# A change to a kernel

A Trainium2 kernel in raw Bass. Each change is traced through the code before it is run; then its result is given, and at the end why.

## The inputs

From the reference program:

~~~python
kernel_name = 'mk_adj_ffn_d1_adj_r2_3ab2ab'
~~~

The reference program's inputs, by name, type and shape:

~~~text
x: float32 [1354, 256]
adj: float32 [1354, 1354]
L0_gnn_weight: float32 [256, 256]
L0_gnn_bias: float32 [256]
L0_ffn_router_w: float32 [256, 8]
L0_ffn_router_b: float32 [8]
L0_ffn_w1: float32 [8, 256, 512]
L0_ffn_b1: float32 [8, 512]
L0_ffn_wg: float32 [8, 512, 512]
L0_ffn_bg: float32 [8, 512]
L0_ffn_wv: float32 [8, 512, 512]
L0_ffn_bv: float32 [8, 512]
L0_ffn_w2: float32 [8, 512, 256]
L0_ffn_b2: float32 [8, 256]
~~~

## The kernel

This version passes the check below. Parts that the changes do not touch are left out, as marked.

~~~python
from contextlib import ExitStack
import concourse.bass as bass
from concourse import mybir
F32 = mybir.dt.float32
F16 = mybir.dt.float16
I32 = mybir.dt.int32
U32 = mybir.dt.uint32
ALU = mybir.AluOpType
ACT = mybir.ActivationFunctionType
AX = mybir.AxisListType.X
EPS = 1e-5
P = 128
S_ADJ = 1024.0
S_W = 64.0
S_X = 2.0
def gnn_moe(nc, x, adj, gnn_w, gnn_b, router_w, router_b, w1, b1, wg, bg, wv, bv, w2, b2, out, rows_dram):
    N, D = x.shape
    E, _, H = w1.shape
    NT = -(-N // P)
    KD, KH = D // P, H // P
    ROW = D + E
    MAXT = (2 * N + E * P) // P
    LIN = MAXT + NT + 3
    C_W1, C_WG, C_WV, C_W2 = 0, KD * H, KD * H + KH * H, KD * H + 2 * KH * H
    C_END = C_W2 + KH * D
    HALF = C_WV
    PIECE = 1024
    assert C_END == 2 * HALF and HALF % PIECE == 0
    PIECES = C_END // PIECE
    CONV0 = 3
    SH = S_X * S_W
    SV = SH * S_W
    H_SB = 4.0 * S_X * S_W
    D_SC = S_ADJ ** -0.5
    OUT_STORES = 16 * NT
    X_PARTS = [(0, 4), (4, N // P)]
    def rows(t):
        return min(P, N - t * P)
    ctx = ExitStack()
    with ctx:
        def sb(name, shape, dt=F32):
            return ctx.enter_context(nc.sbuf_tensor(name, shape, dt))
        def sem(name):
            return ctx.enter_context(nc.semaphore(name))
        bank = [ctx.enter_context(nc.psum_tensor(f"bank{i}", [P, 512], F32)) for i in range(8)]
        ident = sb("ident", [P, P])
        before = sb("before", [P, P], F16)
        ones = sb("ones", [P, P], F16)
# ... lines 49 to 52 left out
        spare = sb("spare", [P, 1])
# ... lines 54 to 94 left out
        seen = sb("seen", [P, NT + 1, E], F16)
# ... lines 96 to 107 left out
        tiles = sb("tiles", [1, E])
        tiles_below = sb("tiles_below", [1, E, E])
        first = sb("first", [1, E])
        skip = sb("skip", [1, E - 1])
        passed = xn1[0:1].rearrange("p s d -> p (s d)")[:, 0:LIN * (E - 1)].rearrange("p (t e) -> p t e", e=E - 1)
        column = sb("column", [1, LIN])
        table = sb("table", [1, 3 * E + 1], I32)
        columns = sb("columns", [1, LIN], I32)
        grid = sb("grid", [P, E * NT])
        is_pad = sb("is_pad", [P, E * NT])
        src = sb("src", [P, E * NT], U32)
        dst = sb("dst", [P, E * NT], U32)
        dst_of = sb("dst_of", [P, LIN], U32)
        w_hi = sb("w_hi", [P, 2, C_END], F16)
        w_lo = sb("w_lo", [P, 2, C_END], F16)
        src_i = sb("src_i", [P, 1], U32)
        dst_i = sb("dst_i", [P, 1], U32)
        gates = sb("gates", [P, LIN, E])
# ... lines 126 to 128 left out
        def view(n, dt=F16):
            w = n * (2 if dt == F32 else 1)
            v = arena[:, used[0]:used[0] + w]
            used[0] += w
            return v.bitcast(F32) if dt == F32 else v
# ... lines 134 to 137 left out
        silu = view(KH * P, F32).rearrange("p (k n) -> p k n", k=KH)
        gated = view(KH * P, F32).rearrange("p (k n) -> p k n", k=KH)
        y_sb = view(D, F32)
        xg = view(ROW, F32)
        gT_hi = view(KH * P).rearrange("p (k n) -> p k n", k=KH)
        gT_lo = view(KH * P).rearrange("p (k n) -> p k n", k=KH)
        x_in = [sem(f"x_in{n}") for n in range(3)]
# ... lines 145 to 150 left out
        consts = sem("consts")
# ... lines 152 to 182 left out
        mask_ready = sem("mask_ready")
        gate_ready = sem("gate_ready")
        rank_psum = sem("rank_psum")
        at_ready = sem("at_ready")
        list_psum = sem("list_psum")
        count_psum = sem("count_psum")
        table_ready = sem("table_ready")
        src_ready = sem("src_ready")
        dst_ready = sem("dst_ready")
        w_zero = sem("w_zero")
        chain = sem("chain")
        w_hi_ready = sem("w_hi_ready")
        w_ready = sem("w_ready")
        first_copied = sem("first_copied")
        src_copied = sem("src_copied")
        dst_kept = sem("dst_kept")
        dst_copied = sem("dst_copied")
        gathered = sem("gathered")
        xg_free = sem("xg_free")
        xT_psum = sem("xT_psum")
        xhi_ready = sem("xhi_ready")
        x_ready = sem("x_ready")
# ... lines 205 to 211 left out
        gated_ready = sem("gated_ready")
# ... lines 213 to 217 left out
        def expert_columns(buf, slot):
            v = buf[:, slot]
            return (v[:, C_W1:C_WG].rearrange("p (k n) -> p k n", k=KD), v[:, C_WG:C_WV].rearrange("p (k n) -> p k n", k=KH),
                    v[:, C_WV:C_W2].rearrange("p (k n) -> p k n", k=KH), v[:, C_W2:C_END].rearrange("p (k n) -> p k n", k=KH))
        def table_at(eng, column, least, most):
            return eng.value_load(table[0:1, bass.ds(column, 1)], min_val=least, max_val=most)
        def expert_pair(eng, pair):
            first_tile = table_at(eng, 2 * pair, 0, MAXT)
            n = [table_at(eng, 2 * pair + (E + slot), 1, NT) for slot in range(2)]
            split_by = [table_at(eng, 2 * pair + (2 * E + slot), 0, MAXT + 2) for slot in range(2)]
            second_tile = nc.s_assert_within(first_tile + n[0], 1, MAXT,
                                             skip_runtime_bounds_check_because="all tiles together are MAXT at most")
            return [(0, 2 * pair, (2 * pair + (E - 1)) % E, first_tile, n[0], split_by[0]),
                    (1, 2 * pair + 1, 2 * pair, second_tile, n[1], split_by[1])]
        @block.sync
        def _(sp):
            for j in range(NT):
                r = rows(j)
                if j >= 4:
                    sp.wait_ge(adj_ready, j - 3)
                sp.dma_start(adj_stage[j % 4][0:r, :], adj[j * P:j * P + r, :]).then_inc(adj_in[j % 4], 16)
            def load_weights(e, g):
                if g == 0:
                    parts = ((w1, C_W1, C_WG), (wg, C_WG, C_WV))
                else:
                    parts = ((wv, C_WV, C_W2), (w2, C_W2, C_END))
                for src, a, b in parts:
                    v = src[bass.ds(e, 1)].rearrange("e (k p) n -> p (e k) n", p=P)
                    sp.dma_start(stage[:, a:b].rearrange("p (k n) -> p k n", k=v.shape[1]), v).then_inc(stage_in[g], 16)
            sp.wait_ge(adj_ready, NT)
            for g in range(2):
                load_weights(0, g)
            for t in range(NT):
                r = rows(t)
                sp.wait_ge(x1_ready, t + 1)
                sp.dma_start(out[t * P:t * P + r, :], x_sb[0:r, t, :]).then_inc(out_written, 16)
                sp.wait_ge(gate_ready, t + 1)
                sp.dma_start(rows_dram[t * P:t * P + r, :], row[0:r, t % 4, :]).then_inc(row_out[t % 4], 16)
            with sp.Fori(1, E) as e:
                for g in range(2):
                    sp.wait_ge(w_ready, 2 * e + (g - 1))
                    load_weights(e, g)
        @block.gpsimd
        def _(pool):
            pool.memset(ident[:], 0.0).then_inc(consts, 1)
            pool.memset(ones[:], 1.0).then_inc(consts, 1)
            pool.memset(eps[:], EPS).then_inc(consts, 1)
            pool.memset(minus_half[:], -0.5).then_inc(consts, 1)
            pool.iota(iota_p[:], [[1, P]], base=0, channel_multiplier=0, allow_small_or_imprecise_dtypes=True).then_inc(consts, 1)
            pool.iota(iota_s[:], [[1, E * NT]], base=0, channel_multiplier=0, allow_small_or_imprecise_dtypes=True).then_inc(consts, 1)
            pool.iota(iota_e[:], [[0, 2], [1, E]], base=0, channel_multiplier=0, allow_small_or_imprecise_dtypes=True).then_inc(consts, 1)
            pool.iota(token1[:], [[P, NT]], base=1, channel_multiplier=1, allow_small_or_imprecise_dtypes=True).then_inc(consts, 1)
            pool.iota(spare[:], [[1, 1]], base=N + 1, channel_multiplier=1, allow_small_or_imprecise_dtypes=True).then_inc(consts, 1)
            pool.memset(below[:], 1.0).then_inc(consts, 1)
            pool.iota(tile_no[:], [[1, LIN]], base=0, channel_multiplier=0, allow_small_or_imprecise_dtypes=True).then_inc(consts, 1)
            pool.wait_ge(consts, 11)
            pool.affine_select(out=ident[:], in_=ident[:], compare_op=ALU.not_equal, fill=1.0, base=0,
                               pattern=[[-1, P]], channel_multiplier=1).then_inc(consts, 1)
            pool.affine_select(out=before[:], in_=ones[:], compare_op=ALU.is_gt, fill=0.0, base=0,
                               pattern=[[1, P]], channel_multiplier=-1).then_inc(consts, 1)
            pool.affine_select(out=below[:], in_=below[:], compare_op=ALU.is_gt, fill=0.0, base=0,
                               pattern=[[1, E], [-1, E]], channel_multiplier=0).then_inc(consts, 1)
            pool.wait_ge(mv_ready, 1)
            pool.tensor_tensor(rstd1[:], mv[:, :, 1], eps[:], ALU.add).then_inc(eps_added, 1)
            pool.wait_ge(eps_added, 1)
            pool.tensor_tensor(rstd1[:], rstd1[:], minus_half[:], ALU.pow).then_inc(rstd1_ready, 1)
            pool.wait_ge(small_in, SMALL)
            for t in range(NT):
                r = rows(t)
                pool.wait_ge(xn1_ready, t + 1)
                pool.tensor_tensor(x_sb[0:r, t, :], x_sb[0:r, t, :], gnn_b_sb[0:r, :], ALU.add).then_inc(xb_ready, 1)
            for w in (w_hi, w_lo):
                pool.memset(w[:, 1, C_W2:C_END].bitcast(F32), 0.0).then_inc(w_zero, 1)
            pool.memset(gates[:, 0, :], 0.0).then_inc(w_zero, 1)
            pool.iota(dst_of[:, 0:1], [[1, 1]], base=N, channel_multiplier=1).then_inc(w_zero, 1)
# ... lines 293 to 307 left out
                                                 w_hi[:, 0, b:b + PIECE // 2], ALU.subtract)
                    if (a + PIECE) % HALF == 0:
                        ins.then_inc(w_ready, 1)
            def gather(c, copied, kept, tile, count):
                pool.tensor_copy(src_i[:], src[:, bass.ds(c, 1)]).then_inc(copied, 1)
                pool.tensor_copy(dst_of[:, bass.ds(tile + 1, 1)], dst[:, bass.ds(c, 1)]).then_inc(kept, 1)
                pool.wait_ge(table_ready, 1)
                pool.wait_ge(copied, count)
                pool.indirect_dma_start(out=xg, out_offset=None, in_=rows_dram,
                                        in_offset=bass.IndirectOffsetOnAxis(ap=src_i[:, 0:1], axis=0)).then_inc(gathered, 16)
            def add_rows(tile1):
                pool.wait_ge(y_ready, tile1 + 1)
                pool.wait_ge(dst_kept, tile1 + 1)
                pool.wait_ge(summed, 16 * tile1 + 16)
                pool.tensor_copy(dst_i[:], dst_of[:, bass.ds(tile1, 1)]).then_inc(dst_copied, 1)
                pool.wait_ge(table_ready, 1)
                pool.wait_ge(dst_copied, tile1 + 1)
                pool.indirect_dma_start(out=out, out_offset=bass.IndirectOffsetOnAxis(ap=dst_i[:, 0:1], axis=0),
                                        in_=y_out[:], in_offset=None, compute_op=ALU.add).then_inc(summed, 16)
            pool.wait_ge(table_ready, 2)
            total = table_at(pool, 3 * E, E, MAXT)
            c0 = pool.value_load(columns[0:1, 0:1], min_val=0, max_val=E * NT - 1)
            pool.wait_ge(src_ready, 1)
            pool.wait_ge(dst_ready, 1)
            pool.wait_ge(w_zero, 4)
            for s in range(4):
                pool.wait_ge(row_out[s], 16 * len(range(s, NT, 4)))
            gather(c0, first_copied, dst_kept, 0, 1)
            pool.wait_ge(out_written, OUT_STORES)
            with pool.Fori(0, total) as i:
                c = pool.value_load(columns[0:1, bass.ds(i + 1, 1)], min_val=0, max_val=E * NT - 1)
                pool.wait_ge(xg_free, i + 1)
                gather(c, src_copied, dst_kept, i + 1, i + 1)
                add_rows(i)
            add_rows(total)
            pool.wait_ge(summed, 16 * total + 32)
            pool.wait_ge(gathered, 16 * total + 16)
        @block.scalar
        def _(act):
            full = (N // P) * P
# ... lines 348 to 355 left out
                act.dma_start(bias_rows[n * E * KH:(n + 1) * E * KH, :], b.rearrange("e (k p) -> (e k) p", p=P)).then_inc(small_in, 16)
            act.dma_start(b2_sb[:], b2.rearrange("e d -> (e d)").partition_broadcast(P).rearrange("p (e d) -> p e d", e=E)).then_inc(small_in, 16)
            act.wait_ge(small_in, SMALL)
            act.wait_ge(consts, 14)
            act.activation(gnn_w_hi[:], gnn_w_sb[:], ACT.Copy, scale=S_W).then_inc(gnn_w_scaled, 1)
            def adj_hi(j):
                r = rows(j)
                act.wait_ge(adj_in[j % 4], 16 * (j // 4 + 1))
                act.activation(adj_split[0:r, 0, j, :], adj_stage[j % 4][0:r, :], ACT.Copy, scale=S_ADJ).then_inc(adj_hi_ready, 1)
            def h_copy(t):
                r = rows(t)
                act.wait_ge(h_psum, t + 1)
                act.activation(h_sb[0:r, t, :], bank[t % 2][0:r, 0:D], ACT.Copy, scale=H_SB / SH).then_inc(h_ready, 1)
# ... lines 369 to 384 left out
            def weights_hi(slot, g, piece):
                a = g * HALF + piece * PIECE
                return act.activation(w_hi[:, slot, a:a + PIECE], stage[:, a:a + PIECE], ACT.Copy, scale=S_W)
            def xT2_copy(t):
                r, s = rows(t), t % 2
                act.wait_ge(xT2_psum, t + 1)
                act.activation(xnT2[:, s, :, 0:r], bank[2][:, 0:KD * P].rearrange("p (k n) -> p k n", k=KD)[:, :, 0:r],
                               ACT.Copy).then_inc(xT2_ready, 1)
            def exps(t):
                r, s = rows(t), t % 2
                act.wait_ge(negm_ready, t + 1)
                act.activation(ex[0:r, s, :], sc[0:r, s, :], ACT.Exp, bias=neg_m[0:r, s:s + 1],
                               accum_out=esum[0:r, s:s + 1]).then_inc(exp_ready, 1)
# ... lines 398 to 409 left out
            def x_hi(i):
                act.wait_ge(xT_psum, i + 1)
                act.activation(xT_hi, bank[7][:, 0:KD * P].rearrange("p (k n) -> p k n", k=KD), ACT.Copy,
                               scale=S_X).then_inc(xhi_ready, 1)
            def weights_hi_group(e, slot, g):
                act.wait_ge(stage_in[g], 32 * e + 64)
                for piece in range(HALF // PIECE):
                    weights_hi(slot, g, piece).then_inc(w_hi_ready, 1)
            def scaled_y(i, e):
                act.wait_ge(table_ready, 1)
                act.wait_ge(y_sb_ready, i + 1)
                act.wait_ge(summed, 16 * i + 16)
                act.activation(y_out[:], y_sb, ACT.Copy, scale=gates[:, bass.ds(i, 1), bass.ds(e, 1)]).then_inc(y_ready, 1)
            def hidden(i, slot):
                for half in range(2):
                    act.wait_ge(hid_psum, 2 * i + (half + 1))
                    for m in (2 * half, 2 * half + 1):
                        ins = act.activation(hT_hi[:, m, :], bank[half][:, (m % 2) * P:(m % 2 + 1) * P], ACT.Identity,
                                             bias=bias_of[:, slot, 0, m:m + 1])
                    ins.then_inc(hid_hi, 1)
                x_hi(i + 1)
            def gated_units(i, slot):
                for f in range(KH + 1):
                    if f < KH:
                        act.wait_ge(gv_psum, KH * i + (f + 1))
                        act.activation(silu[:, f, :], bank[2 + f][:, 0:P], ACT.Silu, scale=1.0 / SV,
                                       bias=bias_of[:, slot, 1, f:f + 1]).then_inc(silu_ready, 1)
                    if f >= 1:
                        act.wait_ge(gated_f32, KH * i + f)
                        act.activation(gT_hi[:, f - 1, :], gated[:, f - 1, :], ACT.Copy,
                                       scale=1.0 / SV).then_inc(gated_hi, 1)
# ... lines 441 to 459 left out
                        with act.If(split_by > 0):
                            weights_hi_group(e, 1 - slot, 1)
                        act.nop()
            scaled_y(table_at(act, 3 * E, E, MAXT), E - 1)
        @block.vector
        def _(dve):
            links = [0]
            def mark(ins):
                links[0] += 1
                ins.then_inc(chain, 1)
                return links[0]
            def after(marked):
                dve.wait_ge(chain, marked)
            dve.memset(y_out[:], 0.0).then_inc(zero_ready, 1)
# ... lines 474 to 492 left out
            def xT1_lo(t):
                r = rows(t)
                dve.wait_ge(xT1_hi, t + 1)
                dve.scalar_tensor_tensor(out=xnT1[:, 1, :, t * P:t * P + r],
                                         in0=bank[2 + t % 2][:, 0:KD * P].rearrange("p (k n) -> p k n", k=KD)[:, :, 0:r],
                                         scalar=S_X, in1=xnT1[:, 0, :, t * P:t * P + r],
                                         op0=ALU.mult, op1=ALU.subtract).then_inc(xT1_ready, 1)
# ... lines 500 to 530 left out
            def weights_lo(slot, g, piece):
                a = g * HALF + piece * PIECE
                return dve.scalar_tensor_tensor(out=w_lo[:, slot, a:a + PIECE], in0=stage[:, a:a + PIECE], scalar=S_W,
                                                in1=w_hi[:, slot, a:a + PIECE], op0=ALU.mult, op1=ALU.subtract)
            def residual(t):
                r, s = rows(t), t % 2
                dve.wait_ge(agg_psum, t + 1)
                dve.wait_ge(xb_ready, t + 1)
                dve.scalar_tensor_tensor(out=x_sb[0:r, t, :], in0=bank[s][0:r, 0:D], scalar=dinv_out[0:r, t:t + 1],
                                         in1=x_sb[0:r, t, :], op0=ALU.mult, op1=ALU.add).then_inc(x1_ready, 1)
            def normalise(t):
                r, s = rows(t), t % 2
                dve.wait_ge(rstd2_ready, t + 1)
                if t >= 4:
                    dve.wait_ge(row_out[t % 4], 16 * (t // 4))
                dve.tensor_scalar(row[0:r, t % 4, 0:D], x_sb[0:r, t, :], mv2[0:r, s, 0:1], rstd2[0:r, s:s + 1],
                                  ALU.subtract, ALU.mult).then_inc(xn2_ready, 1)
            def token_tiles(n, c, p):
# ... lines 549 to 602 left out
                if p >= 0:
                    dve.tensor_scalar(at_p[0:rp, sp_, 1, :], iota_p[0:rp, :], slot_p[0:rp, 1:2], None, ALU.is_equal)
                    for k in range(2):
                        ins = dve.tensor_scalar(at_c[0:rp, sp_, k, :], iota_s[0:rp, :], slot_c[0:rp, k:k + 1],
                                                token1[0:rp, p:p + 1], ALU.is_equal, ALU.mult)
                    ins.then_inc(at_ready, 1)
                if c >= 0:
                    after(c6)
                    dve.scalar_tensor_tensor(out=row[0:rc, c % 4, D:ROW], in0=ex[0:rc, sc_, :], scalar=erec[0:rc, sc_:sc_ + 1],
                                             in1=mask[0:rc, c, :], op0=ALU.mult, op1=ALU.mult).then_inc(gate_ready, 1)
            dve.wait_ge(small_in, SMALL)
            dve.wait_ge(consts, 14)
            for t in range(NT):
                token_tiles(t, t - 2, t - 3)
                normalise(t)
            token_tiles(None, NT - 2, NT - 3)
            token_tiles(None, NT - 1, NT - 2)
            dve.wait_ge(count_psum, 1)
            a1 = mark(dve.tensor_scalar(cnt_i[:], bank[4][0:1, 0:E], float(P - 1), None, ALU.add))
            after(a1)
            a1 = mark(dve.tensor_scalar(cnt_q[:], cnt_i[:], 7, None, ALU.logical_shift_right))
            after(a1)
            a1 = mark(dve.tensor_scalar(tiles[:], cnt_q[:], 1.0, None, ALU.max))
            after(a1)
            a1 = mark(dve.tensor_tensor(tiles_below[:], below[:], tiles[:].unsqueeze(1).to_broadcast([1, E, E]), ALU.mult))
            dve.tensor_copy(table[:, E:2 * E], tiles[:])
            dve.tensor_scalar(skip[:], tiles[:, 0:E - 1], -1.0, float(NT), ALU.mult, ALU.add)
            dve.memset(table[:, 3 * E - 1:3 * E], 0)
            after(a1)
            a1 = mark(dve.tensor_reduce(first[:], tiles_below[:], AX, ALU.add))
            after(a1)
            dve.tensor_copy(table[:, 0:E], first[:])
            dve.tensor_scalar(table[:, 2 * E:3 * E - 1], first[:, 0:E - 1], 2.0, None, ALU.add)
            dve.tensor_tensor(table[:, 3 * E:3 * E + 1], first[:, E - 1:E], tiles[:, E - 1:E], ALU.add).then_inc(table_ready, 1)
            a1 = mark(dve.tensor_tensor(passed, tile_no[:].unsqueeze(2).to_broadcast([1, LIN, E - 1]),
                                        first[:, 1:E].unsqueeze(1).to_broadcast([1, LIN, E - 1]), ALU.is_ge))
            after(a1)
            a1 = mark(dve.tensor_tensor(passed, passed, skip[:].unsqueeze(1).to_broadcast([1, LIN, E - 1]), ALU.mult))
            after(a1)
            a1 = mark(dve.tensor_reduce(column[:], passed, AX, ALU.add))
            after(a1)
            a1 = mark(dve.tensor_tensor(column[:], column[:], tile_no[:], ALU.add))
            after(a1)
            dve.tensor_scalar(columns[:], column[:], float(E * NT - 1), None, ALU.min).then_inc(table_ready, 1)
            token_tiles(None, -1, NT - 1)
            dve.wait_ge(list_psum, NT)
            a1 = mark(dve.tensor_copy(grid[:], bank[5][:, 0:E * NT]))
            for f in range(KH):
                dve.memset(gT_hi[:, f, :], 0.0)
                dve.memset(gT_lo[:, f, :], 0.0).then_inc(gated_ready, 1)
            after(a1)
            dve.tensor_scalar(src[:], grid[:], -1.0, 0.0, ALU.add, ALU.max).then_inc(src_ready, 1)
            a1 = mark(dve.tensor_scalar(is_pad[:], grid[:], 0.0, spare[:, 0:1], ALU.is_equal, ALU.mult))
            after(a1)
            dve.scalar_tensor_tensor(out=dst[:], in0=grid[:], scalar=-1.0, in1=is_pad[:], op0=ALU.add, op1=ALU.add).then_inc(dst_ready, 1)
            def x_lo(i):
                dve.wait_ge(xhi_ready, i + 1)
                dve.scalar_tensor_tensor(out=xT_lo, in0=bank[7][:, 0:KD * P].rearrange("p (k n) -> p k n", k=KD), scalar=S_X,
                                         in1=xT_hi, op0=ALU.mult, op1=ALU.subtract).then_inc(x_ready, 1)
                dve.tensor_copy(gates[:, bass.ds(i + 1, 1), :], xg[:, D:ROW].unsqueeze(1)).then_inc(xg_free, 1)
            def weights_lo_group(e, slot, g):
                n = HALF // PIECE
                if g == 0:
                    after_e = nc.s_assert_within(e + 1, 1, E - 1, skip_runtime_bounds_check_because="it runs where an expert follows")
                    dve.tensor_copy(bias_of[:, slot], biases[:, :, bass.ds(after_e, 1), :].rearrange("p b e k -> p b (e k)"))
                for piece in range(n):
                    dve.wait_ge(w_hi_ready, 2 * n * e + (2 * n + g * n + piece + 1))
                    ins = weights_lo(slot, g, piece)
                ins.then_inc(w_ready, 1)
            def finish_y(i, e):
                dve.wait_ge(y_psum, i + 1)
                dve.scalar_tensor_tensor(out=y_sb, in0=bank[6][:, 0:D], scalar=1.0 / S_W,
                                         in1=b2_sb[:, bass.ds(e, 1), :].rearrange("p e d -> p (e d)"),
                                         op0=ALU.mult, op1=ALU.add).then_inc(y_sb_ready, 1)
            def hidden(i, slot, e_before):
                for half in range(2):
                    dve.wait_ge(hid_hi, 2 * i + (half + 1))
                    for m in (2 * half, 2 * half + 1):
                        ins = dve.scalar_tensor_tensor(out=hT_lo[:, m, :], in0=bank[half][:, (m % 2) * P:(m % 2 + 1) * P],
                                                       scalar=bias_of[:, slot, 0, m:m + 1], in1=hT_hi[:, m, :],
                                                       op0=ALU.add, op1=ALU.subtract)
                    ins.then_inc(hid_ready, 1)
                x_lo(i + 1)
                finish_y(i, e_before)
            def gated_units(i, slot):
                for f in range(KH + 1):
                    if f < KH:
                        dve.wait_ge(silu_ready, KH * i + (f + 1))
                        dve.scalar_tensor_tensor(out=gated[:, f, :], in0=bank[2 + f][:, P:2 * P], scalar=bias_of[:, slot, 2, f:f + 1],
                                                 in1=silu[:, f, :], op0=ALU.add, op1=ALU.mult).then_inc(gated_f32, 1)
                    if f >= 1:
                        dve.wait_ge(gated_hi, KH * i + f)
                        dve.scalar_tensor_tensor(out=gT_lo[:, f - 1, :], in0=gated[:, f - 1, :], scalar=1.0 / SV,
                                                 in1=gT_hi[:, f - 1, :], op0=ALU.mult, op1=ALU.subtract).then_inc(gated_ready, 1)
            dve.wait_ge(gathered, 16)
            x_lo(0)
            with dve.Fori(0, E // 2) as pair:
                for slot, e, e_before, t0, n, split_by in expert_pair(dve, pair):
# ... lines 701 to 712 left out
                        with dve.If(split_by > 0):
                            weights_lo_group(e, 1 - slot, 1)
                        dve.nop()
            finish_y(table_at(dve, 3 * E, E, MAXT), E - 1)
        @block.tensor
        def _(pe):
            def three(o, a_hi, a_lo, b_hi, b_lo, start, stop):
                pe.matmul(o, a_hi, b_hi, start=start, stop=False, skip_group_check=True)
                pe.matmul(o, a_hi, b_lo, start=False, stop=False, skip_group_check=True)
                return pe.matmul(o, a_lo, b_hi, start=False, stop=stop, skip_group_check=True)
            pe.wait_ge(consts, 14)
            pe.wait_ge(small_in, SMALL)
            nb = 3 * E * KH
            pe.transpose(bank[7][:, 0:nb], bias_rows[:, :], ident[0:nb, 0:nb]).then_inc(bias_T, 1)
            def xT1(t):
                r = rows(t)
                pe.wait_ge(xn1_ready, t + 1)
                if t >= 2:
                    pe.wait_ge(xT1_ready, t - 1)
                for k in range(KD):
                    ins = pe.transpose(bank[2 + t % 2][:, k * P:k * P + r], xn1[0:r, t % 2, k * P:(k + 1) * P], ident[0:r, 0:r])
                ins.then_inc(xT1_psum, 1)
            def h_rows(t):
                r = rows(t)
                pe.wait_ge(xT1_ready, t + 1)
                if t == 0:
                    pe.wait_ge(dve_consts, 1)
                if t >= 2:
                    pe.wait_ge(h_ready, t - 1)
                for k in range(KD):
                    ins = three(bank[t % 2][0:r, 0:D], xnT1[:, 0, k, t * P:t * P + r], xnT1[:, 1, k, t * P:t * P + r],
                                gnn_w_hi[:, k, :], gnn_w_lo[:, k, :], k == 0, k == KD - 1)
                ins.then_inc(h_psum, 1)
            def degrees(j):
                rj = rows(j)
                pe.wait_ge(adj_ready, j + 1)
                for t in range(NT):
                    r = rows(t)
                    for part in range(2):
                        ins = pe.matmul(bank[6][0:r, t:t + 1], adj_split[0:rj, part, j, t * P:t * P + r], ones[0:rj, 0:1],
                                        start=(j == 0 and t == 0 and part == 0), stop=(j == NT - 1 and part == 1), skip_group_check=True)
                return ins
# ... lines 755 to 774 left out
            def xT2(t):
                r, s = rows(t), t % 2
                pe.wait_ge(xn2_ready, t + 1)
                if t >= 1:
                    pe.wait_ge(xT2_ready, t)
                for k in range(KD):
                    ins = pe.transpose(bank[2][:, k * P:k * P + r], row[0:r, t % 4, k * P:(k + 1) * P], ident[0:r, 0:r])
                ins.then_inc(xT2_psum, 1)
            def score(t):
                r, s = rows(t), t % 2
                pe.wait_ge(xT2_ready, t + 1)
                if t >= 1:
                    pe.wait_ge(negm_ready, t)
                for k in range(KD):
                    ins = pe.matmul(bank[3][0:r, 0:E], xnT2[:, s, k, 0:r], router_w_sb[:, k, :], start=(k == 0), stop=(k == KD - 1))
                ins.then_inc(score_psum, 1)
            def ranks(t):
                r = rows(t)
                pe.wait_ge(mask_ready, t + 1)
                if 1 <= t < NT - 1:
                    pe.wait_ge(at_ready, t)
                pe.matmul(bank[4][0:r, 0:E], before[0:r, 0:r], mask[0:r, t, :], start=True, stop=False)
                pe.matmul(bank[4][0:r, 0:E], ones[:, 0:r], seen[:, t, :], start=False, stop=True).then_inc(rank_psum, 1)
            def listing(t):
                r, s = rows(t), t % 2
                pe.wait_ge(at_ready, t + 1)
                for k in range(2):
                    ins = pe.matmul(bank[5][:, 0:E * NT], at_p[0:r, s, k, :], at_c[0:r, s, k, :],
                                    start=(t == 0 and k == 0), stop=(t == NT - 1 and k == 1), skip_group_check=True)
                ins.then_inc(list_psum, 1)
            for t in range(NT + 2):
                if t < NT:
# ... lines 807 to 819 left out
            score(NT - 1)
            ranks(NT - 2)
            listing(NT - 3)
            pe.wait_ge(mask_ready, NT)
            pe.wait_ge(at_ready, NT - 1)
            pe.matmul(bank[4][:, 0:E], ones[:, :], seen[:, NT, :], start=True, stop=True).then_inc(count_psum, 1)
            pe.wait_ge(table_ready, 1)
            ranks(NT - 1)
            listing(NT - 2)
            listing(NT - 1)
            def xT(i):
                pe.wait_ge(gathered, 16 * i + 16)
                for k in range(KD):
                    ins = pe.transpose(bank[7][:, k * P:(k + 1) * P], xg[:, k * P:(k + 1) * P], ident[:, :])
                ins.then_inc(xT_psum, 1)
            pe.wait_ge(bias_ready, 1)
            pe.wait_ge(w_zero, 4)
            xT(0)
            def output_layer(i, slot):
                w2_h, w2_l = expert_columns(w_hi, slot)[3], expert_columns(w_lo, slot)[3]
                for f in range(KH):
                    pe.wait_ge(gated_ready, KH * i + (f + 1))
                    ins = three(bank[6][:, 0:D], gT_hi[:, f, :], gT_lo[:, f, :], w2_h[:, f, :], w2_l[:, f, :],
                                f == 0, f == KH - 1)
                ins.then_inc(y_psum, 1)
            def expert_tile(i, e, slot, slot_before):
                w1_h, wg_h, wv_h, _ = expert_columns(w_hi, slot)
                w1_l, wg_l, wv_l, _ = expert_columns(w_lo, slot)
                pe.wait_ge(w_ready, 2 * e + 2)
                pe.wait_ge(x_ready, i + 1)
                for half in range(2):
                    for m in (2 * half, 2 * half + 1):
                        for k in range(KD):
                            c = slice(m * P, (m + 1) * P)
                            ins = three(bank[half][:, (m % 2) * P:(m % 2 + 1) * P], w1_h[:, k, c], w1_l[:, k, c],
                                        xT_hi[:, k, :], xT_lo[:, k, :], m % 2 == 0 and k == 0, k == KD - 1)
                    ins.then_inc(hid_psum, 1)
                xT(i + 1)
                output_layer(i, slot_before)
                def gate_value(f, k):
                    c = slice(f * P, (f + 1) * P)
                    three(bank[2 + f][:, 0:P], wg_h[:, k, c], wg_l[:, k, c], hT_hi[:, k, :], hT_lo[:, k, :], k == 0, k == KH - 1)
                    return three(bank[2 + f][:, P:2 * P], wv_h[:, k, c], wv_l[:, k, c], hT_hi[:, k, :], hT_lo[:, k, :],
                                 False, k == KH - 1)
                pe.wait_ge(hid_ready, 2 * i + 1)
                for k in range(2):
                    for f in range(KH):
                        gate_value(f, k)
                pe.wait_ge(hid_ready, 2 * i + 2)
                for f in range(KH):
                    for k in range(2, KH):
                        ins = gate_value(f, k)
                    ins.then_inc(gv_psum, 1)
# ... lines 873 to 876 left out
                        with pe.Fori(t0 + 1, t0 + n) as i:
                            expert_tile(i, e, slot, slot)
                        pe.nop()
            output_layer(table_at(pe, 3 * E, E, MAXT), (E - 1) % 2)
SMALL = 16 * 8
_INS = ["x", "adj", "L0_gnn_weight", "L0_gnn_bias", "L0_ffn_router_w", "L0_ffn_router_b", "L0_ffn_w1", "L0_ffn_b1",
        "L0_ffn_wg", "L0_ffn_bg", "L0_ffn_wv", "L0_ffn_bv", "L0_ffn_w2", "L0_ffn_b2"]
def kernel(**inputs):
# ... lines 885 to 890 left out
    for name in _INS:
        a = _np.ascontiguousarray(inputs[name])
        arrays[f"in_{name}"] = a
        args.append(nc.dram_tensor(f"in_{name}", a.shape, _mybir.dt.from_np(a.dtype), kind="ExternalInput").ap())
    n, d = inputs["x"].shape
    e = inputs["L0_ffn_b1"].shape[0]
    args.append(nc.dram_tensor("out", (n + P, d), _mybir.dt.float32, kind="ExternalOutput").ap())
    args.append(nc.dram_tensor("rows", (n, d + e), _mybir.dt.float32, kind="Internal").ap())
# ... lines 899 to 902 left out
~~~

## The check

Each version is built for the chip and then run in the instruction-level simulator with its race detector on. The run must end, and the outputs must be finite and agree with the reference within bounds. A version can fail by a data race, a semaphore race, a deadlock, NaN or inf, wrong values, a read of memory that it has not written, or a refusal by the build. The simulator fills memory that was never written with NaN and refuses most reads of bytes that still belong to an earlier tile. The race detector takes semaphore waits and drains, with what follows from them, as order. Queue order serves between TensorE's matmuls and transposes, except in the row-tile case below; on another engine it does not order a compute instruction's write after an earlier compute instruction's read, whatever the distance. It also counts as data races, when nothing orders them, two engines on one PSUM bank and 32-partition quadrant, reads included; two matmuls from different row tiles of one tiling mode into one bank and quadrant; and two Pool instructions in which different Q7 cores both read or both write the same 16 partitions, the cores being counted from each operand's start partition. A wait on an engine's compute instruction covers its earlier compute instructions. Most reads of SBUF or PSUM bytes last written under another tensor's name are refused, padding included.

## Change 1, to the kernel above

~~~diff
--- before.py
+++ after.py
@@ -111,7 +111,9 @@
         skip = sb("skip", [1, E - 1])
         passed = xn1[0:1].rearrange("p s d -> p (s d)")[:, 0:LIN * (E - 1)].rearrange("p (t e) -> p t e", e=E - 1)
         column = sb("column", [1, LIN])
-        table = sb("table", [1, 3 * E + 1], I32)
+        follows = sb("follows", [1, E // 2])
+        parts = sb("parts", [1, E // 2])
+        table = sb("table", [1, E // 2 + 1], I32)
         columns = sb("columns", [1, LIN], I32)
         grid = sb("grid", [P, E * NT])
         is_pad = sb("is_pad", [P, E * NT])
@@ -138,6 +140,7 @@
         silu = view(KH * P, F32).rearrange("p (k n) -> p k n", k=KH)
         gated = view(KH * P, F32).rearrange("p (k n) -> p k n", k=KH)
         y_sb = view(D, F32)
+        landing = view(ROW, F32)
         xg = view(ROW, F32)
         gT_hi = view(KH * P).rearrange("p (k n) -> p k n", k=KH)
         gT_lo = view(KH * P).rearrange("p (k n) -> p k n", k=KH)
@@ -198,7 +201,7 @@
         dst_kept = sem("dst_kept")
         dst_copied = sem("dst_copied")
         gathered = sem("gathered")
-        xg_free = sem("xg_free")
+        xg_ready = sem("xg_ready")
         xT_psum = sem("xT_psum")
         xhi_ready = sem("xhi_ready")
         x_ready = sem("x_ready")
@@ -219,16 +222,18 @@
             v = buf[:, slot]
             return (v[:, C_W1:C_WG].rearrange("p (k n) -> p k n", k=KD), v[:, C_WG:C_WV].rearrange("p (k n) -> p k n", k=KH),
                     v[:, C_WV:C_W2].rearrange("p (k n) -> p k n", k=KH), v[:, C_W2:C_END].rearrange("p (k n) -> p k n", k=KH))
-        def table_at(eng, column, least, most):
-            return eng.value_load(table[0:1, bass.ds(column, 1)], min_val=least, max_val=most)
+        def tiles_in_all(eng):
+            return eng.value_load(table[0:1, E // 2:E // 2 + 1], min_val=E, max_val=MAXT)
         def expert_pair(eng, pair):
-            first_tile = table_at(eng, 2 * pair, 0, MAXT)
-            n = [table_at(eng, 2 * pair + (E + slot), 1, NT) for slot in range(2)]
-            split_by = [table_at(eng, 2 * pair + (2 * E + slot), 0, MAXT + 2) for slot in range(2)]
-            second_tile = nc.s_assert_within(first_tile + n[0], 1, MAXT,
-                                             skip_runtime_bounds_check_because="all tiles together are MAXT at most")
-            return [(0, 2 * pair, (2 * pair + (E - 1)) % E, first_tile, n[0], split_by[0]),
-                    (1, 2 * pair + 1, 2 * pair, second_tile, n[1], split_by[1])]
+            word = eng.value_load(table[0:1, bass.ds(pair, 1)], min_val=0, max_val=(1 << 15) - 1)
+            def field(value, least, most):
+                return nc.s_assert_within(value, least, most, skip_runtime_bounds_check_because="the word was packed from such values")
+            t0 = field(word & 63, 0, MAXT)
+            n0 = field((word >> 6) & 15, 1, NT)
+            n1 = field((word >> 10) & 15, 1, NT)
+            t1 = nc.s_assert_within(t0 + n0, 1, MAXT, skip_runtime_bounds_check_because="all tiles together are MAXT at most")
+            return [(0, 2 * pair, (2 * pair + (E - 1)) % E, t0, n0, t0 + 2),
+                    (1, 2 * pair + 1, 2 * pair, t1, n1, (t1 + 2) * (word >> 14))]
         @block.sync
         def _(sp):
             for j in range(NT):
@@ -269,14 +274,16 @@
             pool.iota(token1[:], [[P, NT]], base=1, channel_multiplier=1, allow_small_or_imprecise_dtypes=True).then_inc(consts, 1)
             pool.iota(spare[:], [[1, 1]], base=N + 1, channel_multiplier=1, allow_small_or_imprecise_dtypes=True).then_inc(consts, 1)
             pool.memset(below[:], 1.0).then_inc(consts, 1)
+            pool.memset(follows[:], float(1 << 14)).then_inc(consts, 1)
             pool.iota(tile_no[:], [[1, LIN]], base=0, channel_multiplier=0, allow_small_or_imprecise_dtypes=True).then_inc(consts, 1)
-            pool.wait_ge(consts, 11)
+            pool.wait_ge(consts, 12)
             pool.affine_select(out=ident[:], in_=ident[:], compare_op=ALU.not_equal, fill=1.0, base=0,
                                pattern=[[-1, P]], channel_multiplier=1).then_inc(consts, 1)
             pool.affine_select(out=before[:], in_=ones[:], compare_op=ALU.is_gt, fill=0.0, base=0,
                                pattern=[[1, P]], channel_multiplier=-1).then_inc(consts, 1)
             pool.affine_select(out=below[:], in_=below[:], compare_op=ALU.is_gt, fill=0.0, base=0,
                                pattern=[[1, E], [-1, E]], channel_multiplier=0).then_inc(consts, 1)
+            pool.memset(follows[:, E // 2 - 1:E // 2], 0.0).then_inc(consts, 1)
             pool.wait_ge(mv_ready, 1)
             pool.tensor_tensor(rstd1[:], mv[:, :, 1], eps[:], ALU.add).then_inc(eps_added, 1)
             pool.wait_ge(eps_added, 1)
@@ -308,40 +315,53 @@
                                                  w_hi[:, 0, b:b + PIECE // 2], ALU.subtract)
                     if (a + PIECE) % HALF == 0:
                         ins.then_inc(w_ready, 1)
-            def gather(c, copied, kept, tile, count):
+            def gather(to):
+                pool.indirect_dma_start(out=to, out_offset=None, in_=rows_dram,
+                                        in_offset=bass.IndirectOffsetOnAxis(ap=src_i[:, 0:1], axis=0)).then_inc(gathered, 16)
+            def gather_column(c, copied, tile, count):
                 pool.tensor_copy(src_i[:], src[:, bass.ds(c, 1)]).then_inc(copied, 1)
-                pool.tensor_copy(dst_of[:, bass.ds(tile + 1, 1)], dst[:, bass.ds(c, 1)]).then_inc(kept, 1)
+                pool.tensor_copy(dst_of[:, bass.ds(tile + 1, 1)], dst[:, bass.ds(c, 1)]).then_inc(dst_kept, 1)
                 pool.wait_ge(table_ready, 1)
                 pool.wait_ge(copied, count)
-                pool.indirect_dma_start(out=xg, out_offset=None, in_=rows_dram,
-                                        in_offset=bass.IndirectOffsetOnAxis(ap=src_i[:, 0:1], axis=0)).then_inc(gathered, 16)
+                gather(landing)
             def add_rows(tile1):
                 pool.wait_ge(y_ready, tile1 + 1)
-                pool.wait_ge(dst_kept, tile1 + 1)
                 pool.wait_ge(summed, 16 * tile1 + 16)
                 pool.tensor_copy(dst_i[:], dst_of[:, bass.ds(tile1, 1)]).then_inc(dst_copied, 1)
                 pool.wait_ge(table_ready, 1)
                 pool.wait_ge(dst_copied, tile1 + 1)
                 pool.indirect_dma_start(out=out, out_offset=bass.IndirectOffsetOnAxis(ap=dst_i[:, 0:1], axis=0),
                                         in_=y_out[:], in_offset=None, compute_op=ALU.add).then_inc(summed, 16)
-            pool.wait_ge(table_ready, 2)
-            total = table_at(pool, 3 * E, E, MAXT)
-            c0 = pool.value_load(columns[0:1, 0:1], min_val=0, max_val=E * NT - 1)
-            pool.wait_ge(src_ready, 1)
-            pool.wait_ge(dst_ready, 1)
-            pool.wait_ge(w_zero, 4)
             for s in range(4):
                 pool.wait_ge(row_out[s], 16 * len(range(s, NT, 4)))
-            gather(c0, first_copied, dst_kept, 0, 1)
+            pool.wait_ge(src_ready, 1)
+            gather(xg)
+            pool.wait_ge(dst_ready, 1)
+            pool.tensor_copy(dst_of[:, 1:2], dst[:, 0:1]).then_inc(dst_kept, 1)
+            pool.wait_ge(table_ready, 2)
+            total = tiles_in_all(pool)
+            c1 = pool.value_load(columns[0:1, 1:2], min_val=0, max_val=E * NT - 1)
+            pool.wait_ge(gathered, 16)
+            pool.tensor_copy(gates[:, 1, :], xg[:, D:ROW])
+            gather_column(c1, first_copied, 1, 1)
+            pool.wait_ge(w_zero, 4)
             pool.wait_ge(out_written, OUT_STORES)
             with pool.Fori(0, total) as i:
-                c = pool.value_load(columns[0:1, bass.ds(i + 1, 1)], min_val=0, max_val=E * NT - 1)
-                pool.wait_ge(xg_free, i + 1)
-                gather(c, src_copied, dst_kept, i + 1, i + 1)
+                left, kept = i + 1, i + 2
+                pool.wait_ge(dst_kept, left)
+                pool.wait_ge(gathered, 16 * i + 32)
+                c = pool.value_load(columns[0:1, bass.ds(kept, 1)], min_val=0, max_val=E * NT - 1)
+                pool.wait_ge(table_ready, 1)
+                pool.wait_ge(xT_psum, left)
+                pool.tensor_copy(xg[:, 0:D], landing[:, 0:D])
+                pool.tensor_copy(gates[:, bass.ds(kept, 1), :], landing[:, D:ROW].unsqueeze(1)).then_inc(xg_ready, 1)
+                pool.wait_ge(xg_ready, left)
+                gather_column(c, src_copied, kept, left)
                 add_rows(i)
+            pool.wait_ge(dst_kept, total + 1)
             add_rows(total)
             pool.wait_ge(summed, 16 * total + 32)
-            pool.wait_ge(gathered, 16 * total + 16)
+            pool.wait_ge(gathered, 16 * total + 32)
         @block.scalar
         def _(act):
             full = (N // P) * P
@@ -356,7 +376,7 @@
                 act.dma_start(bias_rows[n * E * KH:(n + 1) * E * KH, :], b.rearrange("e (k p) -> (e k) p", p=P)).then_inc(small_in, 16)
             act.dma_start(b2_sb[:], b2.rearrange("e d -> (e d)").partition_broadcast(P).rearrange("p (e d) -> p e d", e=E)).then_inc(small_in, 16)
             act.wait_ge(small_in, SMALL)
-            act.wait_ge(consts, 14)
+            act.wait_ge(consts, 16)
             act.activation(gnn_w_hi[:], gnn_w_sb[:], ACT.Copy, scale=S_W).then_inc(gnn_w_scaled, 1)
             def adj_hi(j):
                 r = rows(j)
@@ -460,7 +480,7 @@
                         with act.If(split_by > 0):
                             weights_hi_group(e, 1 - slot, 1)
                         act.nop()
-            scaled_y(table_at(act, 3 * E, E, MAXT), E - 1)
+            scaled_y(tiles_in_all(act), E - 1)
         @block.vector
         def _(dve):
             links = [0]
@@ -611,31 +631,41 @@
                     dve.scalar_tensor_tensor(out=row[0:rc, c % 4, D:ROW], in0=ex[0:rc, sc_, :], scalar=erec[0:rc, sc_:sc_ + 1],
                                              in1=mask[0:rc, c, :], op0=ALU.mult, op1=ALU.mult).then_inc(gate_ready, 1)
             dve.wait_ge(small_in, SMALL)
-            dve.wait_ge(consts, 14)
+            dve.wait_ge(consts, 16)
             for t in range(NT):
                 token_tiles(t, t - 2, t - 3)
                 normalise(t)
             token_tiles(None, NT - 2, NT - 3)
             token_tiles(None, NT - 1, NT - 2)
+            token_tiles(None, -1, NT - 1)
+            for f in range(KH):
+                dve.memset(gT_hi[:, f, :], 0.0)
+                dve.memset(gT_lo[:, f, :], 0.0).then_inc(gated_ready, 1)
+            dve.wait_ge(list_psum, NT)
+            a1 = mark(dve.tensor_scalar(src[:], bank[5][:, 0:E * NT], -1.0, 0.0, ALU.add, ALU.max))
+            after(a1)
+            dve.tensor_copy(src_i[:], src[:, 0:1]).then_inc(src_ready, 1)
             dve.wait_ge(count_psum, 1)
             a1 = mark(dve.tensor_scalar(cnt_i[:], bank[4][0:1, 0:E], float(P - 1), None, ALU.add))
+            dve.tensor_copy(grid[:], bank[5][:, 0:E * NT])
             after(a1)
             a1 = mark(dve.tensor_scalar(cnt_q[:], cnt_i[:], 7, None, ALU.logical_shift_right))
             after(a1)
             a1 = mark(dve.tensor_scalar(tiles[:], cnt_q[:], 1.0, None, ALU.max))
+            mark(dve.tensor_scalar(is_pad[:], grid[:], 0.0, spare[:, 0:1], ALU.is_equal, ALU.mult))
             after(a1)
+            mark(dve.scalar_tensor_tensor(out=parts[:], in0=tiles[:, 0::2], scalar=64.0, in1=follows[:], op0=ALU.mult, op1=ALU.add))
             a1 = mark(dve.tensor_tensor(tiles_below[:], below[:], tiles[:].unsqueeze(1).to_broadcast([1, E, E]), ALU.mult))
-            dve.tensor_copy(table[:, E:2 * E], tiles[:])
-            dve.tensor_scalar(skip[:], tiles[:, 0:E - 1], -1.0, float(NT), ALU.mult, ALU.add)
-            dve.memset(table[:, 3 * E - 1:3 * E], 0)
             after(a1)
             a1 = mark(dve.tensor_reduce(first[:], tiles_below[:], AX, ALU.add))
-            after(a1)
-            dve.tensor_copy(table[:, 0:E], first[:])
-            dve.tensor_scalar(table[:, 2 * E:3 * E - 1], first[:, 0:E - 1], 2.0, None, ALU.add)
-            dve.tensor_tensor(table[:, 3 * E:3 * E + 1], first[:, E - 1:E], tiles[:, E - 1:E], ALU.add).then_inc(table_ready, 1)
+            a2 = mark(dve.scalar_tensor_tensor(out=parts[:], in0=tiles[:, 1::2], scalar=1024.0, in1=parts[:], op0=ALU.mult, op1=ALU.add))
+            after(a2)
+            dve.tensor_tensor(table[:, 0:E // 2], parts[:], first[:, 0::2], ALU.add)
+            dve.tensor_tensor(table[:, E // 2:E // 2 + 1], first[:, E - 1:E], tiles[:, E - 1:E], ALU.add).then_inc(table_ready, 1)
+            dve.tensor_scalar(skip[:], tiles[:, 0:E - 1], -1.0, float(NT), ALU.mult, ALU.add)
             a1 = mark(dve.tensor_tensor(passed, tile_no[:].unsqueeze(2).to_broadcast([1, LIN, E - 1]),
                                         first[:, 1:E].unsqueeze(1).to_broadcast([1, LIN, E - 1]), ALU.is_ge))
+            dve.scalar_tensor_tensor(out=dst[:], in0=grid[:], scalar=-1.0, in1=is_pad[:], op0=ALU.add, op1=ALU.add).then_inc(dst_ready, 1)
             after(a1)
             a1 = mark(dve.tensor_tensor(passed, passed, skip[:].unsqueeze(1).to_broadcast([1, LIN, E - 1]), ALU.mult))
             after(a1)
@@ -644,22 +674,10 @@
             a1 = mark(dve.tensor_tensor(column[:], column[:], tile_no[:], ALU.add))
             after(a1)
             dve.tensor_scalar(columns[:], column[:], float(E * NT - 1), None, ALU.min).then_inc(table_ready, 1)
-            token_tiles(None, -1, NT - 1)
-            dve.wait_ge(list_psum, NT)
-            a1 = mark(dve.tensor_copy(grid[:], bank[5][:, 0:E * NT]))
-            for f in range(KH):
-                dve.memset(gT_hi[:, f, :], 0.0)
-                dve.memset(gT_lo[:, f, :], 0.0).then_inc(gated_ready, 1)
-            after(a1)
-            dve.tensor_scalar(src[:], grid[:], -1.0, 0.0, ALU.add, ALU.max).then_inc(src_ready, 1)
-            a1 = mark(dve.tensor_scalar(is_pad[:], grid[:], 0.0, spare[:, 0:1], ALU.is_equal, ALU.mult))
-            after(a1)
-            dve.scalar_tensor_tensor(out=dst[:], in0=grid[:], scalar=-1.0, in1=is_pad[:], op0=ALU.add, op1=ALU.add).then_inc(dst_ready, 1)
             def x_lo(i):
                 dve.wait_ge(xhi_ready, i + 1)
                 dve.scalar_tensor_tensor(out=xT_lo, in0=bank[7][:, 0:KD * P].rearrange("p (k n) -> p k n", k=KD), scalar=S_X,
                                          in1=xT_hi, op0=ALU.mult, op1=ALU.subtract).then_inc(x_ready, 1)
-                dve.tensor_copy(gates[:, bass.ds(i + 1, 1), :], xg[:, D:ROW].unsqueeze(1)).then_inc(xg_free, 1)
             def weights_lo_group(e, slot, g):
                 n = HALF // PIECE
                 if g == 0:
@@ -694,7 +712,6 @@
                         dve.wait_ge(gated_hi, KH * i + f)
                         dve.scalar_tensor_tensor(out=gT_lo[:, f - 1, :], in0=gated[:, f - 1, :], scalar=1.0 / SV,
                                                  in1=gT_hi[:, f - 1, :], op0=ALU.mult, op1=ALU.subtract).then_inc(gated_ready, 1)
-            dve.wait_ge(gathered, 16)
             x_lo(0)
             with dve.Fori(0, E // 2) as pair:
                 for slot, e, e_before, t0, n, split_by in expert_pair(dve, pair):
@@ -713,14 +730,14 @@
                         with dve.If(split_by > 0):
                             weights_lo_group(e, 1 - slot, 1)
                         dve.nop()
-            finish_y(table_at(dve, 3 * E, E, MAXT), E - 1)
+            finish_y(tiles_in_all(dve), E - 1)
         @block.tensor
         def _(pe):
             def three(o, a_hi, a_lo, b_hi, b_lo, start, stop):
                 pe.matmul(o, a_hi, b_hi, start=start, stop=False, skip_group_check=True)
                 pe.matmul(o, a_hi, b_lo, start=False, stop=False, skip_group_check=True)
                 return pe.matmul(o, a_lo, b_hi, start=False, stop=stop, skip_group_check=True)
-            pe.wait_ge(consts, 14)
+            pe.wait_ge(consts, 16)
             pe.wait_ge(small_in, SMALL)
             nb = 3 * E * KH
             pe.transpose(bank[7][:, 0:nb], bias_rows[:, :], ident[0:nb, 0:nb]).then_inc(bias_T, 1)
@@ -791,7 +808,7 @@
             def ranks(t):
                 r = rows(t)
                 pe.wait_ge(mask_ready, t + 1)
-                if 1 <= t < NT - 1:
+                if t >= 1:
                     pe.wait_ge(at_ready, t)
                 pe.matmul(bank[4][0:r, 0:E], before[0:r, 0:r], mask[0:r, t, :], start=True, stop=False)
                 pe.matmul(bank[4][0:r, 0:E], ones[:, 0:r], seen[:, t, :], start=False, stop=True).then_inc(rank_psum, 1)
@@ -820,21 +837,18 @@
             score(NT - 1)
             ranks(NT - 2)
             listing(NT - 3)
-            pe.wait_ge(mask_ready, NT)
-            pe.wait_ge(at_ready, NT - 1)
-            pe.matmul(bank[4][:, 0:E], ones[:, :], seen[:, NT, :], start=True, stop=True).then_inc(count_psum, 1)
-            pe.wait_ge(table_ready, 1)
             ranks(NT - 1)
             listing(NT - 2)
             listing(NT - 1)
-            def xT(i):
-                pe.wait_ge(gathered, 16 * i + 16)
+            pe.matmul(bank[4][:, 0:E], ones[:, :], seen[:, NT, :], start=True, stop=True).then_inc(count_psum, 1)
+            def xT(i, rows_there):
+                pe.wait_ge(*rows_there)
                 for k in range(KD):
                     ins = pe.transpose(bank[7][:, k * P:(k + 1) * P], xg[:, k * P:(k + 1) * P], ident[:, :])
                 ins.then_inc(xT_psum, 1)
             pe.wait_ge(bias_ready, 1)
             pe.wait_ge(w_zero, 4)
-            xT(0)
+            xT(0, (gathered, 16))
             def output_layer(i, slot):
                 w2_h, w2_l = expert_columns(w_hi, slot)[3], expert_columns(w_lo, slot)[3]
                 for f in range(KH):
@@ -854,7 +868,7 @@
                             ins = three(bank[half][:, (m % 2) * P:(m % 2 + 1) * P], w1_h[:, k, c], w1_l[:, k, c],
                                         xT_hi[:, k, :], xT_lo[:, k, :], m % 2 == 0 and k == 0, k == KD - 1)
                     ins.then_inc(hid_psum, 1)
-                xT(i + 1)
+                xT(i + 1, (xg_ready, i + 1))
                 output_layer(i, slot_before)
                 def gate_value(f, k):
                     c = slice(f * P, (f + 1) * P)
@@ -877,7 +891,7 @@
                         with pe.Fori(t0 + 1, t0 + n) as i:
                             expert_tile(i, e, slot, slot)
                         pe.nop()
-            output_layer(table_at(pe, 3 * E, E, MAXT), (E - 1) % 2)
+            output_layer(tiles_in_all(pe), (E - 1) % 2)
 SMALL = 16 * 8
 _INS = ["x", "adj", "L0_gnn_weight", "L0_gnn_bias", "L0_ffn_router_w", "L0_ffn_router_b", "L0_ffn_w1", "L0_ffn_b1",
         "L0_ffn_wg", "L0_ffn_bg", "L0_ffn_wv", "L0_ffn_bv", "L0_ffn_w2", "L0_ffn_b2"]
~~~

### Trace

1. The hunks in order:
 - Tensors: `follows` and `parts` are [1, E/2]. `table` shrinks to [1, E/2+1].
 - `landing` is a new arena view ahead of `xg`. `xg_free` becomes `xg_ready`.
 - `expert_pair` unpacks one packed word per pair. `tiles_in_all` loads the total.
 - Pool constants: two memsets on `follows`. The `consts` counts go 11→12 and 14→16.
 - Pool gathers: tile 0 goes to `xg`, later tiles to `landing`, with Pool copies into `xg` and `gates`. The waits on `dst_kept`, `gathered` and `w_zero` move.
 - ACT: `consts` 16 and `tiles_in_all`.
 - DVE: the last `token_tiles`, the `gT` memsets, `src` and `src_i` move ahead of the counts. The word is packed. `dst` moves up. `x_lo` loses the gates copy, and `wait_ge(gathered, 16)` goes.
 - PE: `ranks` waits for every t ≥ 1. The count matmul moves after the last listing. `pe.wait_ge(table_ready, 1)` goes. `xT` takes its wait as an argument.

2. Constants. Twelve increments come before `wait_ge(consts, 12)`, then three affine_selects and the memset of the last `follows` element make 16. That memset rewrites bytes written before the wait, so it is ordered. DVE, ACT and PE wait for 16. Count and order agree.

3. Packed word. Bits 0-5 hold first, 6-9 the even tiles, 10-13 the odd tiles, and bit 14 is `follows`. `bias_rows` on at most 128 partitions needs 3·E·KH ≤ 128, so E = 8 suits KH = 4. Assuming NT = 8 and MAXT near 24, every field fits, and fp32 is exact below 2^15. For the last pair `follows` is 0, so slot 1 has split_by 0, as the old memset gave. For pair 0, slot 0 has t0+2 = 2, the old `first + 2`. Values agree; whether the builder takes the product of two register values is not decided by printed lines.

4. DVE chain. Is `grid` read too early by `is_pad`? The `grid` copy precedes the cnt_q instruction, and `after(a1)` on cnt_q stands before `tiles` and `is_pad`. The first write of `parts` precedes `tiles_below`, and that is waited for before the second write. `after(a2)` covers `first` and `parts` for both table writes. `dst` reads `is_pad` after those waits. `skip` precedes the `passed` mark that is waited for. Every same-engine read here has its wait.

5. PE banks 4 and 5. `ranks(NT-1)` waits for mask_ready NT and at_ready NT-1, so DVE has used the ranks of NT-2. The count matmul follows `listing(NT-1)`, whose `wait_ge(at_ready, NT)` shows that the ranks of NT-1 were consumed. DVE reads bank 5 after list_psum NT while PE writes bank 4, a different bank. The next writer of bank 5 is `gate_value(3, ..)`, behind x_ready and hid_ready from later DVE instructions. The inner lines of `token_tiles` are partly left out; nothing printed conflicts.

6. Pool, before the loop. `src_i` is written by DVE after `after(a1)` and carries src_ready, which Pool waits for before `gather(xg)`. columns[0] is 0, since first[1] ≥ 1, so src[:, 0:1] is the right column. `wait_ge(gathered, 16)` precedes both the gates copy and the rewrite of `src_i` by `gather_column`. gathered reaches 32 with tile 1 in `landing`.

7. Loop trips.
 - i=0: dst_kept ≥ 1, gathered ≥ 32, xT_psum ≥ 1. `xg` gets tile 1, gates[2] gets its gates, and xg_ready becomes 1. `landing` is then refilled with tile 2 (gathered 48) and dst_of[3] is written.
 - i=5: gathered ≥ 112, xT_psum ≥ 6, gates[7], dst_of[8].
 - i=total-1: gates[total+1], dst_of[total+2], both inside LIN.
 - At the end gathered is 16·total+32, the awaited value.
 `add_rows(i)` reads dst_of[i], the i-th kept write, and dst_kept ≥ i+1 covers it. After the loop, total+1 does too.

8. Can `scaled_y(i)` read gates[i] too early? It waits for summed ≥ 16i+16, reached by the scatter of `add_rows(i-1)`. That scatter is issued after Pool has waited for a dst_copied later than the gates copy. Closed. Does PE's wait on xg_ready close a circle? xT(i+1) needs xg_ready i+1, which needs xT_psum i+1 from xT(i). No cycle.

9. Among the waits that went with removed lines: Pool's xg_free, DVE's gathered 16, and PE's table_ready 1. DVE wrote `table` itself and later waits on chain marks behind it, so its own loads are ordered. For PE, who orders `eng.value_load(table[0:1, bass.ds(pair, 1)])`? PE's waits from the count matmul on are bias_ready, `w_zero, 4` and `xT(0, (gathered, 16))`. Formerly the first gather was issued after `pool.wait_ge(table_ready, 2)`, so gathered also implied the table. Now `gather(xg)` comes after only row_out and `src_ready, 1`. DVE increments src_ready before cnt_i, hence before every table write.

10. Could the four unprinted PE lines before `with pe.Fori(t0 + 1, t0 + n)` hold the wait? The nesting there needs the pair loop, the slot loop, the first tile's `expert_tile`, and a guard, since `pe.nop()` stands at the deeper level. Those four fill the gap. The waits inside `expert_tile` (w_ready, x_ready) come after the load, because t0 is its argument. x_ready also comes from an `x_lo(0)` issued after the table, but that is too late for pair 0.

11. Does another path lead there? w_zero comes from early Pool memsets, and list_psum and count_psum run from PE to DVE. No DVE instruction after the table writes is awaited by PE before its first load. The Trainium skill's overview of the architecture says that engines are independent and synchronise only through semaphores. The write of `table` by DVE and PE's read of it are thus unordered. ACT may share this: its x_hi(0) follows xT_psum, which no longer implies the table, but its deciding lines are left out.

12. Which symptom comes first? Its DMA page gives about 2 µs of fixed cost for a DMA, while DVE needs roughly eight short instructions after src_ready. The table would probably be written in time, so the values would be right and a read of unwritten bytes is less likely. The missing order remains on every schedule.

13. Weighing: packing, counters, buffer rotation and PSUM reuse hold up. The removed `pe.wait_ge(table_ready, 1)`, with the earlier first gather, leaves PE's first word load unordered after DVE's table write. The forecast is a data race on `table`, with an unwritten read as the less likely form. The remaining doubt is whether the unseen PE lines carry a wait.

Verdict before the run: it fails with a data race (chance of passing: 17 in 100).

### Result

The version failed with a data race.

~~~text
RaceCondition: Single-core race (core 0)
READ(table) without proper synchronization with prior op WRITE(table) which is DVE instruction #341, but this READ is only synchronized with DVE instructions through #331.
Prior Instruction I-1599 : DVE TensorTensor wait:S[chain]>=146 out=[dt.int32@table_set:[[5, 1], [1, 4]]] in=[dt.float32@parts_set:[[4, 1], [1, 4]], dt.float32@first_set:[[8, 1], [2, 4]]] op=AluOpType.add 
Current Instruction I-2985 :  PE TensorLoad out=[R[PE_tmp_load_table_2980]] in=[dt.int32@table_set:R[PE_tmp_2983][[5, 1], [1, 1]], dt.int32@table_set:R[PE_tpb_base_hi][[5, 1], [1, 1]]] 
~~~

## Trying a fix

Steps 9 to 11 found this. The unordered `READ(table)` is PE's load I-2985; `WRITE(table)` is DVE #341 (I-1599), the four packed words, while PE knows DVE only through #331. A repair can put `table_ready` 1 before each engine's word load; `expert_pair` serves PE and likely ACT and leaves `xT(0)` early.

~~~diff
--- before.py
+++ after.py
@@ -226,4 +226,5 @@
             return eng.value_load(table[0:1, E // 2:E // 2 + 1], min_val=E, max_val=MAXT)
         def expert_pair(eng, pair):
+            eng.wait_ge(table_ready, 1)
             word = eng.value_load(table[0:1, bass.ds(pair, 1)], min_val=0, max_val=(1 << 15) - 1)
             def field(value, least, most):
~~~

`table_ready` is first incremented on the DVE instruction that writes the total, behind the packed words, so one wait covers all of `table`. To get there DVE needs nothing that stands behind an engine's `expert_pair`, so no circle forms, and its own wait comes after its increment. The later increment to 2 is ordered behind the first. What remains is a second race hidden by this one, perhaps around the arena or in ACT lines left out. Chance of passing: 82 in 100.

The patched version passed the check.

The run confirms that one `eng.wait_ge(table_ready, 1)` in `expert_pair` is enough for the check; the patched version was not run on a chip. It cures the fault and keeps the early first gather and `xT(0)`. It holds back no gather, but it is partly redundant: the wait repeats per pair, and DVE, which writes `table`, did not need it. That ACT loads through `expert_pair` is a guess at left-out lines.

## Why change 1 failed

The check takes semaphore waits, with what follows from them, as order, and a register load is a read like any other. Before the change three things protected PE's load: its direct `pe.wait_ge(table_ready, 1)`, a first gather issued behind `pool.wait_ge(table_ready, 2)`, and `at_ready` NT, awaited in `listing(NT-1)`, since the last `token_tiles` then stood behind the table writes on DVE. The Trainium skill's architecture overview calls unsynchronised concurrent access a real hazard. A chip could therefore load stale words as loop bounds, though the latency of the DMA may hide this.

The trace in hindsight. The forecast was right, and steps 9 and 11 decided it. Step 12 undercounts with "roughly eight short instructions after src_ready": the packed write is the tenth. Step 3 assumed "NT = 8", but x has 1354 rows, so NT = 11 and MAXT = 29, and every field still fits; E = 8 agrees with the message's [5, 1] table. Step 10 reasoned about four left-out PE lines, and the message confirms that they hold no wait that orders the load. Both versions reached the simulator, which settles the doubt in step 3 about the register product: it builds. The passing run leaves open the suspicion in step 11 about ACT, since a wait in `expert_pair` would order ACT too if ACT calls it.

To carry over. When a gather or other producer is issued earlier, list everything its semaphore used to imply for each engine that waits on it, and check register loads such as `value_load` against the write of the table they read, above all where a direct wait on that table is removed too.
